# A change to a kernel

A Trainium2 kernel in raw Bass. Each change is traced through the code before it is run; then its result is given, and at the end why.

## The inputs

From the reference program:

~~~python
kernel_name = 'mk_gnn_resnorm_d4_gnn_r16_01fff4'
~~~

The reference program's inputs, by name, type and shape:

~~~text
x: float32 [6250, 128]
src: int32 [100000]
dst: int32 [100000]
edge_attr_3: float32 [100000, 3]
edge_weight: float32 [100000]
L0_gnn_W_att_w: float32 [128, 128]
L0_gnn_W_att_b: float32 [128]
L0_gnn_W1_w: float32 [128, 128]
L0_gnn_W1_b: float32 [128]
L0_gnn_W2_w: float32 [128, 128]
L0_gnn_W2_b: float32 [128]
L0_gnn_a: float32 [256, 1]
L1_gnn_Wq: float32 [128, 128]
L1_gnn_Wk: float32 [128, 128]
L1_gnn_Wv: float32 [128, 128]
L1_gnn_We: float32 [3, 4]
L1_gnn_Wo: float32 [128, 128]
L1_gnn_bo: float32 [128]
L1_gnn_Wm: float32 [256, 128]
L1_gnn_bm: float32 [128]
L2_gnn_We1: float32 [256, 64]
L2_gnn_be1: float32 [64]
L2_gnn_We2: float32 [64, 64]
L2_gnn_be2: float32 [64]
L2_gnn_Wn1: float32 [192, 128]
L2_gnn_bn1: float32 [128]
L2_gnn_Wn2: float32 [128, 128]
L2_gnn_bn2: float32 [128]
L3_gnn_W1: float32 [128, 128]
L3_gnn_b1: float32 [128]
L3_gnn_W2: float32 [128, 128]
L3_gnn_b2: float32 [128]
~~~

## The kernel

This version passes the check below. Parts that the changes do not touch are left out, as marked.

~~~python
import concourse.bass as bass
from concourse import mybir
from contextlib import ExitStack
F32 = mybir.dt.float32
BF16 = mybir.dt.bfloat16
I32 = mybir.dt.int32
U32 = mybir.dt.uint32
ALU = mybir.AluOpType
ACT = mybir.ActivationFunctionType
AX = mybir.AxisListType
P = 128
D = 128
N, E = 6250, 100000
ET = -(-E // P)
BT = 4
NT = -(-N // (P * BT)) * BT
NB = NT // BT
NP = NT * P
G = 4
RING = 4
USED = -(-N // P)
STEPS = -(-(ET + USED - 1) // (G * RING)) * G * RING
GROUPS = STEPS // G
ITERS = GROUPS // RING
SB = -(-STEPS // P)
COLS = SB * P
# ... lines 27 to 33 left out
AW = 132
H, HD = 4, 32
# ... lines 36 to 45 left out
class Chain:
    def __init__(self, eng, sem, base=0):
        self.eng, self.sem, self.base, self.n = eng, sem, base, 0
    def __call__(self, instruction):
        self.n += 1
        return instruction.then_inc(self.sem, 1)
    def wait(self):
        self.eng.wait_ge(self.sem, self.base + self.n)
# ... lines 54 to 63 left out
def build(nc, x, edge_i, edge_f, W_att_w, W_att_b, W1_w, W1_b, W2_w, W2_b, a_vec,
# ... lines 65 to 67 left out
    with ctx:
# ... lines 69 to 71 left out
        def sem(name, early_only=True):
            if early_only and early_sems is not None:
                early_sems.append(early.enter_context(nc.semaphore(name)))
                return early_sems[-1]
            return ctx.enter_context(nc.semaphore(name))
        def dram(name, shape):
            return nc.dram_tensor(name, shape, F32, kind="Internal").ap()
        t0 = dram("table_attention", [NP, 2 * D])
# ... lines 80 to 89 left out
        xs = sb("x_nodes", [P, NT, D])
# ... lines 91 to 93 left out
        arena = sb("arena", [P, NT * 3 * D // 2 + RING * G * 2 * D])
# ... lines 95 to 102 left out
        src_t = sb("src_t", [P, COLS], I32)
        dst_score = look[:, :, :].rearrange("p t c -> p (t c)")
# ... lines 105 to 126 left out
        ident = sb("ident", [P, P])
# ... lines 128 to 137 left out
        w_in = sb("w_in", [P, 3, D])
        a2 = sb("a2", [P, 2])
        ab = sb("ab", [P, 1])
        w0 = sb("w0", [P, AW])
        wad = sb("wad", [P, 4])
        b0 = sb("b0", [P, AW])
        w2T = sb("w2T", [P, D])
# ... lines 145 to 147 left out
        web = sb("web", [P, 3 * H])
# ... lines 149 to 158 left out
        wn2 = sb("wn2", [P, D])
        bn2b = sb("bn2b", [P, D])
        wg1 = sb("wg1", [P, D])
        wg2 = sb("wg2", [P, D])
        bg1c = sb("bg1c", [P, 1])
# ... lines 164 to 170 stand in the diff
        stat = sb("stat", [P, BT, 8])
        mv = sb("mv", [P, BT, 2])
        rs = sb("rs", [P, NT, 2 * H])
        top = sb("top", [1, 4])
        kv_row = ew[0:1, 0:ET]
        last_i = key[0:1, 0:ET].bitcast(I32)
# ... lines 177 to 183 stand in the diff
        keys = accf[:, 0:ET]
        one_row = accf[:, ET:2 * ET]
        src_f = accf[:, 2 * ET:2 * ET + COLS]
        attr = [hot[:, :, :, :].rearrange("p a b c -> p (a b c)").bitcast(F32)[:, 0:COLS],
                hotT[:, :, :].rearrange("p a b -> p (a b)").bitcast(F32)[:, 0:COLS],
                wide[:, :, :, :].rearrange("p a b c -> p (a b c)")[:, 0:COLS]]
        ok_row = wide[:, :, :, :].rearrange("p a b c -> p (a b c)")[:, COLS:2 * COLS]
# ... lines 191 to 203 left out
        bank = [pair[n // 2][:, (n % 2) * 512:(n % 2 + 1) * 512] for n in range(8)]
        tile_rows = ringf[:, 0:2 * COLS].bitcast(I32).rearrange("p (b e r) -> p b e r", b=SB, e=2)
# ... lines 206 to 221 left out
        rounds = sem("gather_rounds", False)
        gathered = [sem(f"gathered{g}", False) for g in range(RING)]
        conv_gathered = [sem(f"conv_gathered{g}", False) for g in range(CRING)]
        conv_count = [0] * CRING
        slots_out = sem("slots_out", False)
        gcount = [0]
        v, s_, t_, q_ = nc.vector, nc.scalar, nc.tensor, nc.gpsimd
        loaded_dst, loaded_w, loaded_x = sem("loaded_dst"), sem("loaded_w"), sem("loaded_x")
        iota_made, const_made = sem("iota_made"), sem("const_made")
        prep_v = sem("prep_vector")
        node_out, steps_got, keys_done, tiles_done = sem("node_out"), sem("steps_got"), sem("keys_done"), sem("tiles_done")
        rows_ready, rows_T, rows_kept = sem("rows_ready"), sem("rows_T"), sem("rows_kept")
        w_T, scratch_used, node_in = sem("w_T"), sem("scratch_used"), sem("node_in")
        tile_row_done, keys_T = sem("tile_row_done"), sem("keys_T")
# ... lines 236 to 241 stand in the diff
            def _(sp):
                with nc.allow_non_contiguous_dma(reason="last dst of each tile, columns of biases"):
                    sp.dma_start(last_i[:, :], edge_i[:, 2 * P - 1:2 * P].rearrange("t one -> one t")).then_inc(loaded_dst, 16)
                    def w(dst, src):
                        NW[0] += 16
# ... lines 247 to 258 stand in the diff
                    w(wq[:, :], Wq)
                    row(web[:, :], We.rearrange("c h -> (c h)"))
                    w(wo[:, :], Wo)
                    w(boc[:, :], bo.rearrange("(o one) -> o one", one=1))
                    w(wm[:, :, :], Wm.rearrange("(c p) o -> p c o", p=P))
                    row(bmb[:, :], bm)
# ... lines 265 to 271 left out
                    w(bn1c[:, :], bn1.rearrange("(o one) -> o one", one=1))
                    w(wn2[:, :], Wn2)
                    row(bn2b[:, :], bn2)
                    w(wg1[:, :], G1)
# ... lines 276 to 286 stand in the diff
                    sp.wait_ge(node_out, 16)
# ... lines 288 to 293 stand in the diff
                sp.wait_ge(slots_out, 16)
                sp.wait_ge(t0_filled, 16)
            @block.gpsimd
            def _(pool):
                q_.iota(iota_i[:, :], pattern=[[1, P]], base=0, channel_multiplier=0).then_inc(iota_made, 1)
                q_.iota(part_i[:, :], pattern=[[P, SB]], base=0, channel_multiplier=1).then_inc(iota_made, 1)
                q_.iota(src_i[0:1, 0:ET], pattern=[[1, ET]], base=0, channel_multiplier=0).then_inc(iota_made, 1)
                q_.memset(ident[:, :], 0.0).then_inc(iota_made, 1)
                q_.memset(pick_last[:, :], 0.0).then_inc(iota_made, 1)
# ... lines 303 to 308 left out
                for b in range(SB):
                    at = bass.IndirectOffsetOnAxis(ap=put_i[:, :, :].rearrange("p a b -> p (a b)")[:, b:b + 1].bitcast(U32), axis=0)
                    q_.indirect_dma_start(got_i[:, b, :], None, edge_i, at).then_inc(steps_got, 16)
                    q_.indirect_dma_start(got_f[:, b, :], None, edge_f, at).then_inc(steps_got, 16)
# ... lines 313 to 315 left out
            def _(dve):
                ch = Chain(dve, prep_v)
                v.memset(tile_rows[:, :, 0, :], 0)
                v.memset(tile_rows[:, :, 1, :], PAD_DST).then_inc(rows_cleared, 1)
# ... lines 320 to 334 left out
                v.tensor_add(kv_row[:, :], kv_row[:, :], junk[0:1, :, :].rearrange("p a b -> p (a b)")[:, 0:ET]).then_inc(tile_row_done, 1)
# ... lines 336 to 352 left out
                for m in (8 * CSLOTS, 4 * CSLOTS, 2 * CSLOTS, CSLOTS):
                    ch.wait()
                    ch(v.tensor_scalar(out=small[:, 3, SB:2 * SB], in0=slot, scalar1=float(m), scalar2=float(-m), op0=ALU.is_ge, op1=ALU.mult))
                    ch.wait()
# ... lines 357 to 362 stand in the diff
                ch(v.tensor_scalar(out=small[:, 0, 0:SB], in0=small[:, 2, 0:SB], scalar1=float(NT - 1), scalar2=None, op0=ALU.min))
                ch.wait()
                v.tensor_copy(part_i[:, :], small[:, 0, 0:SB]).then_inc(tiles_done, 1)
# ... lines 366 to 372 stand in the diff
                ch(v.tensor_scalar(out=pad_key, in0=tile_rows[:, :, 1, :], scalar1=float(1 << KEY_BITS), scalar2=KEY_PAD, op0=ALU.is_ge, op1=ALU.mult))
                ch(v.tensor_copy(sign_i[:, :], part[:, 0:1]))
                ch(v.memset(key[:, COLS:SORT], KEY_PAD))
                ch(v.tensor_scalar(out=part1[:, :], in0=part[:, :], scalar1=1.0, scalar2=None, op0=ALU.add))
                ch.wait()
                ch(v.tensor_tensor(out=keys_i, in0=keys_i, in1=tile_rows[:, :, 1, :], op=ALU.bitwise_or))
# ... lines 379 to 388 left out
                dve.wait_ge(steps_got, 32 * SB)
                ch(v.tensor_copy(got_if, got_i))
                ch.wait()
                for b in range(SB):
# ... lines 393 to 400 stand in the diff
                    ch(v.tensor_copy(rel[:, at], c0[:, P:2 * P]))
                    ch(v.tensor_copy(ew[:, at], c0[:, 2 * P:3 * P]))
                    ch(v.tensor_copy(attr[0][:, at], c0[:, 3 * P:4 * P]))
                    ch(v.tensor_copy(attr[1][:, at], c1[:, 0:P]))
                    v.tensor_copy(attr[2][:, at], c1[:, P:2 * P]).then_inc(rows_kept, 1)
                dve.wait_ge(rows_kept, SB)
# ... lines 407 to 409 left out
                ch(v.tensor_scalar(out=ok_row, in0=rel[:, :], scalar1=0.0, scalar2=None, op0=ALU.is_ge))
                ch.wait()
                ch(v.scalar_tensor_tensor(out=ok_row, in0=rel[:, :], scalar=float(P), in1=ok_row, op0=ALU.is_lt, op1=ALU.mult))
                ch.wait()
# ... lines 414 to 430 stand in the diff
                pe.wait_ge(tile_row_done, 1)
# ... lines 432 to 438 stand in the diff
                t_.matmul(bank[5][:, 2:4], ab[:, 0:1].to_broadcast([P, P]), a2[:, :], start=True, stop=True).then_inc(w_T, 1)
                pe.wait_ge(tiles_ready, 1)
# ... lines 441 to 457 stand in the diff
            return a.rearrange("p a b -> p (a b)")
        def arrived(eng, i, g):
            eng.wait_ge(gathered[g], 16 * G * (gcount[0] + i + 1))
        def place(k, g, placed, *columns):
            for now, every in columns + ((idx_now, src_i),):
                last = s_.copy(now[:, g * G:(g + 1) * G], every[:, bass.ds(k * G, G)])
            last.then_inc(placed, 1)
        def gather(pool, i, g, past, table, width, placed):
# ... lines 466 to 470 left out
            pool.sem_inc(rounds, 1)
# ... lines 472 to 492 left out
        def norm_stats(ch, y, var):
            ch.eng.sem_inc(rounds, 1)
# ... lines 495 to 497 left out
            ch.eng.sem_inc(rounds, 1)
# ... lines 499 to 507 left out
        def normalize(act, b, y, outs, factors_made):
            act.wait_ge(factors_made, b + 1)
            for u in range(BT):
                last = s_.activation(outs[u], y[:, u, :], ACT.Identity, scale=stat[:, u, 6:7], bias=stat[:, u, 7:8])
            return last
# ... lines 513 to 583 stand in the diff
        (sort_rows, sort_T, sort_kept, sort_written, sort_last, sort_lastB, sort_steps, sort_rel, sort_relT, sort_slots, sort_nodes,
         sort_out) = (sem(f"sort_{n}") for n in (
             "rows", "T", "kept", "written", "last", "last_spread", "steps", "rel", "rel_T", "slots", "nodes", "out"))
        sort_got = sem("sort_got", False)
        sort_rows_out = sem("sort_rows_out")
        rel_out = junk[:, 1, :].bitcast(BF16)[:, 0:COLS]
# ... lines 590 to 593 left out
        with nc.Block() as block:
            @block.vector
            def _(dve):
                regs = node_regs(dve, "l0_node", RING)
                now_at = [0]
                def sorting():
# ... lines 600 to 619 left out
                    def turn():
                        ch.wait()
                        turned.append((now_at[0], now, then))
                        dve.sem_inc(sort_rows, 1)
# ... lines 624 to 701 left out
                    v.tensor_tensor(out=then.rearrange("q (b p) -> q b p", **by_block), in0=last_i.rearrange("q (b p) -> q b p", **by_block),
                                    in1=iota[:, 1:1 + SORT // P].unsqueeze(2).to_broadcast([P, SORT // P, P]), op=ALU.add).then_inc(sort_last, 1)
# ... lines 704 to 757 left out
                def step(i, g, past, left):
                    k = i * RING + g
                    ch = Chain(dve, l0_v, 2 * k)
                    add = back(*later(i, g, -2)) if past >= 2 else lambda u: None
# ... lines 762 to 781 left out
                def back(i, g):
                    k = i * RING + g
                    nodes = nodes_of(dve, regs, g)
                    def add(u):
# ... lines 786 to 791 left out
                        v.tensor_add(here, here, bank[2 * (g % 2) + u // 2][:, (u % 2) * AW:(u % 2) * AW + D + 2]).then_inc(l0_acc[u], 1)
# ... lines 793 to 801 left out
                dve.sem_inc(l0_acc[G - 1], 2)
                load_nodes(dve, regs, 0, 0)
                unrolled(step_and_load)
                for g in range(RING - 2, RING):
                    add = back(ITERS - 1, g)
                    for u in range(G):
                        add(u)
                late["gathered"] = True
# ... lines 810 to 816 stand in the diff
                for b in range(SB):
                    at = bass.IndirectOffsetOnAxis(ap=put_i[:, :, :].rearrange("p a b -> p (a b)")[:, b:b + 1].bitcast(U32), axis=0)
                    q_.indirect_dma_start(key[:, b * P:(b + 1) * P], None, sorted_dram, at).then_inc(sort_got, 16)
            @block.sync
            def _(sp):
                sp.wait_ge(sort_rows, len(turned))
                sp.dma_start(sorted_dram.rearrange("(p t) e -> p (t e)", p=P), turned[-1][1]).then_inc(sort_written, 16)
                with nc.allow_non_contiguous_dma(reason="step tables"):
                    sp.wait_ge(sort_nodes, 1)
                    sp.dma_start(step2_node_dram.rearrange("(b p) -> p b", p=P), part_i[:, :]).then_inc(sort_out, 16)
                    sp.wait_ge(sort_slots, 1)
                    sp.dma_start(step2_slot_dram.rearrange("(b p) -> p b", p=P), slot_i[:, :]).then_inc(sort_out, 16)
                sp.wait_ge(sort_rows_out, 1)
                sp.dma_start(rel2_dram.rearrange("(b p e) -> p b e", p=P, b=SB), rel_out.rearrange("p (b e) -> p b e", b=SB)).then_inc(sort_out, 16)
                sp.wait_ge(sort_out, 48)
            @block.scalar
            def _(act):
                turns = {at: (n, columns) for n, (at, _, columns) in enumerate(turned)}
                def keep_turned(n, columns):
                    for h in range(2):
                        act.wait_ge(sort_T, 2 * n + h + 1)
                        s_.copy(columns[:, h * 512:(h + 1) * 512], bank[4 + h]).then_inc(sort_kept, 1)
# ... lines 839 to 857 left out
            def _(pe):
                turns = {at: (n, rows) for n, (at, rows, _) in enumerate(turned)}
                def turn(n, rows):
                    pe.wait_ge(sort_rows, n + 1)
                    for b in range(SORT // P):
                        last = t_.transpose(pair[2][:, b * P:(b + 1) * P], rows[:, b * P:(b + 1) * P], ident[:, :])
                        if b % 4 == 3:
                            last.then_inc(sort_T, 1)
# ... lines 866 to 889 left out
        (n1_hn, n1_c, n1_mixed, n1_prod, n1_prodT, n1_prodT_kept, n1_mm, n1_xn, n1_xnT, n1_xnT_kept, n1_kv_mm, n1_q_mm, n1_kv_kept, n1_q0,
         n1_cx, t1_out, t1_free, n1_copied, n1_v, n1_deg, n1_dis, n1_var, n1_std) = (sem(f"n1_{n}") for n in (
             "hn", "c", "mixed", "prod", "prodT", "prodT_kept", "mm", "xn", "xnT", "xnT_kept", "kv_mm", "q_mm", "kv_kept", "q0",
             "c_x", "t1_out", "t1_free", "copied", "vector", "deg", "dis", "var", "std"))
        n1_factors = sem("n1_factors")
        N1 = 2 + NORM
        with nc.Block() as block:
            @block.vector
            def _(dve):
# ... lines 899 to 907 left out
                def batch(b, past, left):
# ... lines 909 to 912 left out
                    v.tensor_tensor(out=flat(tY), in0=bank[1][:, :], in1=flat(tC), op=ALU.add).then_inc(n1_mixed, 1)
# ... lines 914 to 942 left out
            def _(pe):
                def turn(b):
                    pe.wait_ge(n1_prod, b + 1)
                    for u in range(BT):
                        last = t_.transpose(bank[0][:, u * P:(u + 1) * P], tB[:, u, :], ident[:, :])
                    last.then_inc(n1_prodT, 1)
# ... lines 949 to 953 left out
                def project(b):
# ... lines 955 to 983 left out
            def _(act):
                def front(b):
                    act.wait_ge(n1_prodT, b + 1)
                    s_.copy(rT[:, 0, :], bank[0][:, :]).then_inc(n1_prodT_kept, 1)
# ... lines 988 to 991 left out
                def keys_values(b):
# ... lines 993 to 995 left out
                    s_.copy(flat(tKV[:, 2:4, :]), bank[4][:, :]).then_inc(n1_kv_kept, 1)
                def batch(b, past, left):
# ... lines 998 to 1003 left out
                    normalize(act, b, xs[:, tiles(b), :], [tN[:, u, :] for u in range(BT)], n1_factors).then_inc(n1_xn, 1)
# ... lines 1005 to 1009 left out
                    s_.copy(rT[:, 1, :], bank[2][:, :]).then_inc(n1_xnT_kept, 1)
                act.sem_inc(n1_kv_kept, 1)
# ... lines 1012 to 1019 left out
            def _(pool):
                def front(b, before=True):
# ... lines 1022 to 1024 left out
                    pool.sem_inc(rounds, 1)
                    q_.tensor_tensor(out=tC, in0=tA, in1=xs[:, tiles(b), :], op=ALU.add).then_inc(n1_cx, 1)
                    pool.wait_ge(n1_cx, b + 1)
                    q_.tensor_tensor(out=tC, in0=tC, in1=b2[:, :].unsqueeze(1).to_broadcast([P, BT, D]), op=ALU.add).then_inc(n1_c, 1)
                def batch(b, past, left):
# ... lines 1030 to 1032 left out
                    pool.sem_inc(rounds, 1)
                    q_.tensor_copy(xs[:, tiles(b), :], tN).then_inc(n1_copied, 1)
                pool.sem_inc(n1_copied, 1)
# ... lines 1036 to 1039 left out
            def _(sp):
                sp.sem_inc(t1_free, 1)
                with sp.Fori(0, NB) as b:
                    sp.wait_ge(n1_kv_kept, b + 2)
                    sp.dma_start(t1.rearrange("(t p) c -> p t c", p=P)[:, tiles(b), :], tKV).then_inc(t1_out, 16)
                    sp.wait_ge(t1_out, 16 * b + 16)
                    sp.sem_inc(t1_free, 1)
        (l1_placed, l1_away, l1_hot, l1_hotT, l1_hot_kept, l1_q, l1_gm, l1_gmT, l1_top, l1_topB, l1_neg, l1_p, l1_wide, l1_sum,
         l1_v) = (sem(f"l1_{n}") for n in (
             "placed", "away", "hot", "hotT", "hot_kept", "query", "group_max", "group_max_T", "top", "top_spread", "neg_top", "prob",
             "wide", "sum", "vector"))
        l1_acc = [sem(f"l1_acc{u}") for u in range(G)]
        TR, QB, MB, SUM = bank[0], (bank[1], bank[2]), bank[3], 4
        with nc.Block() as block:
            @block.gpsimd
            def _(pool):
                pool.wait_ge(t1_out, 16 * NB)
                edge_rounds(pool, lambda i, g, past, left: gather(pool, i, g, past, t1, 2 * D, l1_placed))
            @block.scalar
            def _(act):
# ... lines 1060 to 1064 left out
                def far_away(i, g, past):
# ... lines 1066 to 1069 left out
                    for u in range(G):
                        last = s_.activation(away[:, u * P:(u + 1) * P], iota[:, :], ACT.Abs, scale=-1.0,
                                             bias=rel_now[:, g * G + u:g * G + u + 1])
                    last.then_inc(l1_away, 1)
                def one_hot(i, g, past):
# ... lines 1075 to 1078 left out
                    s_.activation(flat(hotf[:, g, :, :]), away, ACT.Relu, scale=-1.0, bias=1.0).then_inc(l1_hot, 1)
# ... lines 1080 to 1082 left out
                def weights(i, g):
                    act.wait_ge(l1_neg, i * RING + g + 1)
                    s_.activation(wide[:, g, :, D:AW], lg[:, g, 1, :].rearrange("p (u h) -> p u h", u=G), ACT.Exp,
                                  bias=small[:, g, 1:2])
                    s_.activation(small[:, g, 2:3], small[:, (g - 1) % RING, 1:2], ACT.Exp, scale=-1.0,
                                  bias=small[:, g, 1:2]).then_inc(l1_p, 1)
# ... lines 1089 to 1109 left out
            def _(pe):
                regs = node_regs(pe, "l1_q")
                def turn(i, g):
                    pe.wait_ge(l1_hot, i * RING + g + 1)
                    for u in range(G):
                        last = t_.transpose(TR[:, u * P:(u + 1) * P], hotf[:, g, u, :], ident[:, :])
                    last.then_inc(l1_hotT, 1)
# ... lines 1117 to 1151 left out
            def _(dve):
                regs = node_regs(dve, "l1_node")
                L1 = 5
                def add(i, g, u, nodes):
# ... lines 1156 to 1224 left out
            def _(sp):
                for used in early_sems[0::4]:
                    sp.sem_clear(used)
            @block.scalar
            def _(act):
                for used in early_sems[1::4]:
                    act.sem_clear(used)
            @block.vector
            def _(dve):
                for used in early_sems[2::4]:
                    dve.sem_clear(used)
            @block.tensor
            def _(pe):
                for used in early_sems[3::4]:
                    pe.sem_clear(used)
# ... lines 1240 to 1250 left out
        with nc.Block() as block:
# ... lines 1252 to 1331 left out
            def _(pe):
                def turn(b):
                    pe.wait_ge(n2_staged, b + 1)
                    for u in range(BT):
                        last = t_.transpose(bank[2][:, u * P:(u + 1) * P], tX[:, u, :], ident[:, :])
                    last.then_inc(n2_xT, 1)
                    pe.wait_ge(n2_agg, b + 1)
                    for u in range(BT):
                        last = t_.transpose(bank[0][:, u * P:(u + 1) * P], tB[:, u, :], ident[:, :])
                    last.then_inc(n2_aggT, 1)
                def project(b):
                    pe.wait_ge(n2_aggT_kept, b + 1)
                    t_.matmul(bank[1][:, :], wo[:, :], rT[:, 0, :], start=True, stop=True).then_inc(n2_o_mm, 1)
# ... lines 1345 to 1438 left out
            def _(sp):
                sp.dma_start(step2_node, step2_node_dram[0:STEPS].rearrange("(one s) -> one s", one=1)).then_inc(n2_rows, 16)
                sp.dma_start(step2_slot, step2_slot_dram[0:STEPS].rearrange("(one s) -> one s", one=1)).then_inc(n2_rows, 16)
                sp.sem_inc(t2_free, 1)
                with sp.Fori(0, NB) as b:
                    sp.wait_ge(n2_e_kept, b + 1)
                    sp.dma_start(t2.rearrange("(t p) c -> p t c", p=P)[:, tiles(b), :], tT2).then_inc(t2_out, 16)
                    sp.wait_ge(t2_out, 16 * b + 16)
                    sp.sem_inc(t2_free, 1)
                sp.wait_ge(n2_rows, 32)
# ... lines 1449 to 1467 left out
        with nc.Block() as block:
# ... lines 1469 to 1471 left out
            def _(pool):
                def step(i, g, k):
                    pool.wait_ge(l2_placed, from_group(k, LAG))
                    landed(pool, i, g, k)
                    pool.sem_inc(rounds, 1)
                    for u in range(CG):
                        slot = g * CG + u
                        q_.indirect_dma_start(mlp_ring[:, slot * EH:(slot + 1) * EH], None, t2, bass.IndirectOffsetOnAxis(
                            ap=idx_now[:, slot:slot + 1].bitcast(U32), axis=0)).then_inc(conv_gathered[g], 16)
                pool.wait_ge(t2_out, 16 * NB)
                conv_rounds(pool, step, CTILE_GROUPS)
            @block.sync
            def _(sp):
                def rows(k, n):
                    sp.dma_start(rel_rows[:, n, :], rel2_dram[bass.ds(k * CG * P, 2 * CG * P)].partition_broadcast(P)).then_inc(l2_rel_in[n], 16)
                for n in range(2):
                    rows(2 * n, n)
                with sp.Fori(1, CSTEP_GROUPS // 4) as i:
                    for n in range(2):
                        sp.wait_ge(l2_hotT, i * 4 + 2 * n - 2)
                        rows(i * 4 + 2 * n, n)
# ... lines 1493 to 1526 left out
            def _(pe):
# ... lines 1528 to 1538 left out
                def turn(k, g):
                    pe.wait_ge(l2_s1, k + 1)
                    at_least(pe, l2_s1T_kept, k, 0)
                    pe.sem_inc(rounds, 1)
                    for u in range(CG // 2):
                        at = slice(u * P, (u + 1) * P)
                        last = t_.transpose(ST[:, at], junk[:, g % 2, at], ident[:, :])
                    last.then_inc(l2_s1T, 1)
# ... lines 1547 to 1580 left out
            def _(dve):
                first = [dve.alloc_register(f"l2_node{g}") for g in range(2)]
# ... lines 1583 to 1604 left out
                def add(k, g):
# ... lines 1606 to 1636 left out
            def _(sp):
                with sp.Fori(0, NB) as b:
                    sp.wait_ge(n3_t_kept, b + 1)
                    sp.dma_start(t3.rearrange("(t p) c -> p t c", p=P)[:, tiles(b), :], tab[:, tiles(b), 0:D]).then_inc(t3_out, 16)
                sp.wait_ge(slots_out, 16)
                sp.dma_start(step_slot, step_slot_dram[0:STEPS].rearrange("(one s) -> one s", one=1)).then_inc(n3_slots, 16)
                sp.wait_ge(t3_out, 16 * NB)
                sp.wait_ge(n3_slots, 16)
# ... lines 1645 to 1773 left out
        def convolution(name, table, table_out):
            placed, hot_made, summed, added = (sem(f"{name}_{n}") for n in ("placed", "hot", "sum", "acc"))
            with nc.Block() as block:
# ... lines 1777 to 1831 left out
                def _(dve):
                    first = [dve.alloc_register(f"{name}_node{g}") for g in range(2)]
# ... lines 1834 to 1878 left out
            def _(pe):
                with pe.Fori(0, NB) as b:
                    pe.wait_ge(n4_r, b + 1)
                    for u in range(BT):
                        last = t_.transpose(bank[0][:, u * P:(u + 1) * P], tB[:, u, :], ident[:, :])
                    last.then_inc(n4_rT, 1)
                    pe.wait_ge(n4_rT_kept, b + 1)
                    pe.wait_ge(n4_kept, b + 1)
                    for u in range(BT):
                        last = t_.matmul(bank[1][:, u * P:(u + 1) * P], rT[:, 0, u * P:(u + 1) * P], wg2[:, :], start=True, stop=True)
                    last.then_inc(n4_mm, 1)
            @block.scalar
            def _(act):
                with act.Fori(0, NB) as b:
                    act.wait_ge(n4_rT, b + 1)
                    s_.activation(rT[:, 0, :], bank[0][:, :], ACT.Relu, bias=bg1c[:, 0:1]).then_inc(n4_rT_kept, 1)
            @block.gpsimd
            def _(pool):
                pool.wait_ge(n4_own, NB)
                q_.memset(acc_all[:, :, :], 0.0)
            @block.sync
            def _(sp):
                sp.sem_inc(n4_kept, 1)
                with sp.Fori(0, NB) as b:
                    sp.wait_ge(n4_kept, b + 2)
                    sp.dma_start(t4.rearrange("(t p) c -> p t c", p=P)[:, tiles(b), :], tab[:, tiles(b), 0:D]).then_inc(t4_out, 16)
                sp.wait_ge(t4_out, 16 * NB)
# ... lines 1906 to 1931 left out
            def _(act):
                def batch(b, past, left):
                    if past:
                        act.wait_ge(n5_done, b)
                    root(act, b, n5_var, n5_std)
                    normalize(act, b, xs[:, tiles(b), :], [flat(tab[:, bass.ds(b * BT + u, 1), 0:D]) for u in range(BT)],
                              n5_factors).then_inc(n5_done, 1)
                batch_rounds(act, batch)
            @block.gpsimd
            def _(pool):
                def front(b):
                    q_.tensor_tensor(out=tC, in0=xs[:, tiles(b), :], in1=bg2[:, :].unsqueeze(1).to_broadcast([P, BT, D]),
                                     op=ALU.add).then_inc(n5_c, 1)
                def batch(b, past, left):
                    if left:
                        pool.wait_ge(n5_var, b + 1)
                        pool.sem_inc(rounds, 1)
                        front(b + 1)
                front(0)
                batch_rounds(pool, batch)
            @block.sync
            def _(sp):
                with sp.Fori(0, NB) as b:
                    sp.wait_ge(n5_done, b + 1)
                    sp.dma_start(out.rearrange("(t p) c -> p t c", p=P)[:, tiles(b), :], tab[:, tiles(b), 0:D]).then_inc(n5_out, 16)
                sp.wait_ge(n5_out, 16 * NB)
# ... lines 1958 to 1972 left out
              "edge_i": _np.concatenate([tiled(a["src"], 0), tiled(a["dst"], PAD_DST)], axis=1),
# ... lines 1974 to 1982 left out
~~~

## The check

Each version is built for the chip and then run in the instruction-level simulator with its race detector on. The run must end, and the outputs must be finite and agree with the reference within bounds. A version can fail by a data race, a semaphore race, a deadlock, NaN or inf, wrong values, a read of memory that it has not written, or a refusal by the build. The simulator fills memory that was never written with NaN and refuses most reads of bytes that still belong to an earlier tile.

## Change 1, to the kernel above

~~~diff
--- before.py
+++ after.py
@@ -164,7 +164,8 @@
         bg2 = sb("bg2", [P, D])
         ringf = ring[:, :, :].rearrange("p a b -> p (a b)")
         tA, tB, tC, tX, tN, tY = (ringf[:, n * BT * D:(n + 1) * BT * D].rearrange("p (t d) -> p t d", t=BT) for n in range(6))
-        tT0 = ringf[:, 6 * BT * D:6 * BT * D + BT * AW].rearrange("p (t c) -> p t c", t=BT)
+        T0_AT = 3 * COLS
+        tT0 = [ringf[:, T0_AT + n * BT * AW:T0_AT + (n + 1) * BT * AW].rearrange("p (t c) -> p t c", t=BT) for n in range(2)]
         tT2 = ringf[:, 6 * BT * D:6 * BT * D + BT * EH].rearrange("p (t c) -> p t c", t=BT)
         tKV = ringf[:, 6 * BT * D:8 * BT * D].rearrange("p (t d) -> p t d", t=BT)
         rT = hotf[:, :, :, :].rearrange("p a b c -> p a (b c)")
@@ -177,7 +178,7 @@
         tabf = tab[:, :, :].rearrange("p t c -> p (t c)")
         got_f = tabf[:, 0:SB * 4 * P].rearrange("p (b c) -> p b c", b=SB)
         lookf = look[:, :, :].rearrange("p t c -> p (t c)")
-        got_if = lookf[:, COLS:COLS + SB * 2 * P].rearrange("p (b c) -> p b c", b=SB)
+        got_if = arena[:, NT * D:NT * D + SB * 2 * P].rearrange("p (b c) -> p b c", b=SB)
         got_i = tabf[:, SB * 4 * P:SB * 6 * P].bitcast(I32).rearrange("p (b c) -> p b c", b=SB)
         bias = tabf[:, 0:COLS * H].rearrange("p (s h) -> p s h", h=H)
         accf = acc[:, :, :].rearrange("p t c -> p (t c)")
@@ -236,6 +237,11 @@
         sort_v, pick_made, t0_filled = sem("sort_vector"), sem("pick_made"), sem("t0_filled")
         rows_cleared, loaded_tiles, slots_done, tiles_ready, tiles_T = (
             sem("rows_cleared"), sem("loaded_tiles"), sem("slots_done"), sem("tiles_ready"), sem("tiles_T"))
+        tiles_kept = sem("tiles_kept")
+        loaded_first, w0_made = sem("loaded_first"), sem("w0_made")
+        x_T, xT_kept, t0_mm, t0_kept, score_mm, score_kept = (
+            sem(f"n0_{n}") for n in ("x_T", "xT_kept", "t0_mm", "t0_kept", "score_mm", "score_kept"))
+        t0_out = [sem(f"n0_t0_out{n}") for n in range(2)]
         NW = [0]
         with nc.Block() as block:
             @block.sync
@@ -247,12 +253,19 @@
                         sp.dma_start(dst, src).then_inc(loaded_w, 16)
                     def row(dst, vec):
                         w(dst, vec.partition_broadcast(P))
-                    w(w_in[:, 0, :], W_att_w)
-                    w(w_in[:, 1, :], W1_w)
-                    w(w_in[:, 2, :], W2_w)
-                    w(a2[:, :], a_vec.rearrange("(c o) one -> o (c one)", c=2))
-                    w(ab[:, :], W_att_b.rearrange("(o one) -> o one", one=1))
-                    row(b0[:, 0:D], W1_b)
+                    def first(dst, src):
+                        sp.dma_start(dst, src).then_inc(loaded_first, 16)
+                    sp.wait_ge(rows_cleared, 1)
+                    for b in range(SB):
+                        n = min(P, ET - b * P)
+                        sp.dma_start(tile_rows[0:n, b, :, :].rearrange("p e r -> p (e r)"), edge_i[b * P:b * P + n, :]).then_inc(loaded_tiles, 16)
+                    first(w_in[:, 0, :], W_att_w)
+                    first(w_in[:, 1, :], W1_w)
+                    first(w_in[:, 2, :], W2_w)
+                    first(a2[:, :], a_vec.rearrange("(c o) one -> o (c one)", c=2))
+                    first(ab[:, :], W_att_b.rearrange("(o one) -> o one", one=1))
+                    first(b0[:, 0:D], W1_b.partition_broadcast(P))
+                    sp.dma_start(xs[:, :, :], x.rearrange("(t p) d -> p t d", p=P)).then_inc(loaded_x, 16)
                     row(b2[:, :], W2_b)
                     w(wkv[:, 0:D], Wk)
                     w(wkv[:, D:2 * D], Wv)
@@ -276,11 +289,6 @@
                     w(wg2[:, :], G2)
                     w(bg1c[:, :], g1b.rearrange("(o one) -> o one", one=1))
                     row(bg2[:, :], g2b)
-                    sp.dma_start(xs[:, :, :], x.rearrange("(t p) d -> p t d", p=P)).then_inc(loaded_x, 16)
-                    sp.wait_ge(rows_cleared, 1)
-                    for b in range(SB):
-                        n = min(P, ET - b * P)
-                        sp.dma_start(tile_rows[0:n, b, :, :].rearrange("p e r -> p (e r)"), edge_i[b * P:b * P + n, :]).then_inc(loaded_tiles, 16)
                     sp.dma_start(t0[:, AW:2 * D], x[:, AW - D:D]).then_inc(t0_filled, 16)
                     sp.wait_ge(tiles_done, 1)
                     sp.dma_start(step_node_dram.rearrange("(b p) -> p b", p=P), part_i[:, :]).then_inc(node_out, 16)
@@ -288,6 +296,11 @@
                     sp.dma_start(step_node[:, :], step_node_dram.rearrange("(one s) -> one s", one=1)).then_inc(node_in, 16)
                     sp.wait_ge(slots_done, 1)
                     sp.dma_start(step_slot_dram.rearrange("(b p) -> p b", p=P), slot_i[:, :]).then_inc(slots_out, 16)
+                for b in range(NB):
+                    sp.wait_ge(t0_kept, b + 1)
+                    sp.dma_start(t0.rearrange("(t p) c -> p t c", p=P)[:, b * BT:(b + 1) * BT, 0:AW], tT0[b % 2]).then_inc(t0_out[b % 2], 16)
+                sp.wait_ge(t0_out[0], 16 * ((NB + 1) // 2))
+                sp.wait_ge(t0_out[1], 16 * (NB // 2))
                 sp.wait_ge(loaded_x, 16)
                 sp.wait_ge(loaded_w, NW[0])
                 sp.wait_ge(node_in, 16)
@@ -357,6 +370,19 @@
                     ch(v.tensor_add(slot, slot, small[:, 3, SB:2 * SB]))
                 ch.wait()
                 v.tensor_copy(slot_i[:, :], slot).then_inc(slots_done, 1)
+                ch(v.memset(b0[:, D:D + 1], 1.0))
+                ch(v.memset(b0[:, D + 2:AW], 0.0))
+                ch(v.memset(w0[:, D:AW], 0.0))
+                ch.wait()
+                dve.wait_ge(w_T, 1)
+                ch(v.tensor_copy(w0[:, 0:D], bank[4][:, 0:D]))
+                ch(v.tensor_copy(w2T[:, :], bank[4][:, D:2 * D]))
+                ch(v.tensor_copy(w0[:, D + 1:D + 2], bank[5][:, 0:1]))
+                ch(v.tensor_copy(wad[:, 0:1], bank[5][:, 1:2]))
+                ch(v.tensor_copy(b0[:, D + 1:D + 2], bank[5][:, 2:3]))
+                ch(v.tensor_copy(wad[:, 1:2], bank[5][:, 3:4]))
+                ch.wait()
+                dve.sem_inc(w0_made, 1)
                 dve.wait_ge(loaded_tiles, 16 * SB)
                 v.tensor_copy(tile_rows_f.rearrange("p (b r) -> p b r", b=SB), tile_rows[:, :, 0, :]).then_inc(tiles_ready, 1)
                 ch.wait()
@@ -366,7 +392,7 @@
                 ch(v.tensor_scalar(out=small[:, 3, 0:SB], in0=small[:, 2, 0:SB], scalar1=float(P), scalar2=None, op0=ALU.mult))
                 dve.wait_ge(tiles_T, 1)
                 ch(v.tensor_copy(src_t[:, 0:512], bank[6][:, :]))
-                ch(v.tensor_copy(src_t[:, 512:COLS], bank[7][:, 0:COLS - 512]))
+                v.tensor_copy(src_t[:, 512:COLS], bank[7][:, 0:COLS - 512]).then_inc(tiles_kept, 1)
                 keys_i = key[:, 0:COLS].bitcast(I32).rearrange("p (b r) -> p b r", b=SB)
                 ch(v.tensor_scalar(out=keys_i, in0=tile_rows[:, :, 0, :], scalar1=KEY_BITS, scalar2=KEY_TOP,
                                    op0=ALU.logical_shift_left, op1=ALU.bitwise_or))
@@ -393,8 +419,17 @@
                     last = v.tensor_scalar(out=got_if[:, b, P:2 * P], in0=got_if[:, b, P:2 * P],
                                            scalar1=small[:, 3, b:b + 1], scalar2=None, op0=ALU.subtract)
                 last.then_inc(rows_ready, 1)
+                def t0_rows(b):
+                    dve.wait_ge(t0_mm, b + 1)
+                    if b >= 2:
+                        dve.wait_ge(t0_out[b % 2], 16 * (b // 2))
+                    for j in range(2):
+                        last = v.tensor_add(tT0[b % 2][:, 2 * j:2 * j + 2, :], bank[5 + j][:, 0:2 * AW].rearrange("p (t c) -> p t c", t=2),
+                                            b0[:, :].unsqueeze(1).to_broadcast([P, 2, AW]))
+                    last.then_inc(t0_kept, 1)
                 for b in range(SB):
                     at = slice(b * P, (b + 1) * P)
+                    t0_rows(b)
                     dve.wait_ge(rows_T, b + 1)
                     c0, c1 = bank[2 * (b % 2)], bank[2 * (b % 2) + 1]
                     ch(v.tensor_copy(src_f[:, at], c0[:, 0:P]))
@@ -414,17 +449,21 @@
                 ch(v.tensor_scalar(out=ok_row, in0=ok_row, scalar1=-1.0, scalar2=BIG, op0=ALU.add, op1=ALU.mult))
                 ch(v.memset(neg_max[:, :], BIG))
                 v.memset(top[:, :], -BIG).then_inc(scratch_used, 1)
-                ch(v.memset(b0[:, D:D + 1], 1.0))
-                ch(v.memset(b0[:, D + 2:AW], 0.0))
-                ch(v.memset(w0[:, D:AW], 0.0))
-                ch.wait()
-                dve.wait_ge(w_T, 1)
-                ch(v.tensor_copy(w0[:, 0:D], bank[4][:, 0:D]))
-                ch(v.tensor_copy(w2T[:, :], bank[4][:, D:2 * D]))
-                ch(v.tensor_copy(w0[:, D + 1:D + 2], bank[5][:, 0:1]))
-                ch(v.tensor_copy(wad[:, 0:1], bank[5][:, 1:2]))
-                ch(v.tensor_copy(b0[:, D + 1:D + 2], bank[5][:, 2:3]))
-                ch(v.tensor_copy(wad[:, 1:2], bank[5][:, 3:4]))
+                t0_rows(SB)
+                t0_rows(SB + 1)
+                dve.wait_ge(loaded_w, NW[0])
+                ch.wait()
+                b = SB + 2
+                for c in range(3):
+                    for h in range(H):
+                        if c:
+                            ch.wait()
+                        ch(v.scalar_tensor_tensor(out=bias[:, 0:STEPS, h], in0=attr[c][:, 0:STEPS], scalar=web[:, c * H + h:c * H + h + 1],
+                                                  in1=bias[:, 0:STEPS, h] if c else ok_row[:, 0:STEPS], op0=ALU.mult, op1=ALU.add))
+                        if h % 2 and b < NB:
+                            t0_rows(b)
+                            b += 1
+                assert b == NB
                 ch.wait()
             @block.tensor
             def _(pe):
@@ -432,7 +471,7 @@
                 t_.matmul(bank[0][:, 0:512], ones[0:1, :], kv_row[:, 0:512], start=True, stop=True)
                 t_.matmul(bank[1][:, 0:ET - 512], ones[0:1, :], kv_row[:, 512:ET], start=True, stop=True).then_inc(keys_T, 1)
                 pe.wait_ge(const_made, 1)
-                pe.wait_ge(loaded_w, NW[0])
+                pe.wait_ge(loaded_first, 16 * 6)
                 t_.transpose(bank[4][:, 0:D], w_in[:, 1, :], ident[:, :])
                 t_.transpose(bank[4][:, D:2 * D], w_in[:, 2, :], ident[:, :])
                 t_.matmul(bank[5][:, 0:2], w_in[:, 0, :], a2[:, :], start=True, stop=True)
@@ -441,17 +480,54 @@
                 for b in range(SB):
                     last = t_.transpose(bank[6 + b // 4][:, b % 4 * P:(b % 4 + 1) * P], tile_rows_f[:, b * P:(b + 1) * P], ident[:, :])
                 last.then_inc(tiles_T, 1)
-                pe.wait_ge(rows_ready, 1)
-                for b in range(SB):
+                def turn(b):
+                    if b:
+                        pe.wait_ge(xT_kept, b)
+                    for u in range(BT):
+                        last = t_.transpose(bank[4][:, u * P:(u + 1) * P], xs[:, b * BT + u, :], ident[:, :])
+                    last.then_inc(x_T, 1)
+                def project(b):
+                    pe.wait_ge(xT_kept, b + 1)
+                    if b:
+                        pe.wait_ge(t0_kept, b)
+                    for u in range(BT):
+                        last = t_.matmul(bank[5 + u // 2][:, (u % 2) * AW:(u % 2 + 1) * AW],
+                                         rT[:, b % 2, u * P:(u + 1) * P], w0[:, :], start=True, stop=True)
+                    last.then_inc(t0_mm, 1)
+                def score(b):
+                    if b:
+                        pe.wait_ge(score_kept, b)
+                    t_.matmul(bank[7][:, :], wad[:, 0:1].to_broadcast([P, P]), rT[:, b % 2, :], start=True, stop=True).then_inc(score_mm, 1)
+                pe.wait_ge(w0_made, 1)
+                pe.wait_ge(tiles_kept, 1)
+                pe.wait_ge(loaded_x, 16)
+                turn(0)
+                for b in range(NB):
+                    project(b)
+                    if b + 1 < NB:
+                        turn(b + 1)
+                    score(b)
+                    if b < SB:
+                        if b == 0:
+                            pe.wait_ge(rows_ready, 1)
+                        if b >= 2:
+                            pe.wait_ge(rows_kept, b - 1)
+                        c0, c1 = bank[2 * (b % 2)], bank[2 * (b % 2) + 1]
+                        t_.transpose(c0[:, 0:P], got_if[:, b, 0:P], ident[:, :])
+                        t_.transpose(c0[:, P:2 * P], got_if[:, b, P:2 * P], ident[:, :])
+                        t_.transpose(c0[:, 2 * P:3 * P], got_f[:, b, 0:P], ident[:, :])
+                        t_.transpose(c0[:, 3 * P:4 * P], got_f[:, b, P:2 * P], ident[:, :])
+                        t_.transpose(c1[:, 0:P], got_f[:, b, 2 * P:3 * P], ident[:, :])
+                        t_.transpose(c1[:, P:2 * P], got_f[:, b, 3 * P:4 * P], ident[:, :]).then_inc(rows_T, 1)
+            @block.scalar
+            def _(act):
+                for b in range(NB):
+                    act.wait_ge(x_T, b + 1)
                     if b >= 2:
-                        pe.wait_ge(rows_kept, b - 1)
-                    c0, c1 = bank[2 * (b % 2)], bank[2 * (b % 2) + 1]
-                    t_.transpose(c0[:, 0:P], got_if[:, b, 0:P], ident[:, :])
-                    t_.transpose(c0[:, P:2 * P], got_if[:, b, P:2 * P], ident[:, :])
-                    t_.transpose(c0[:, 2 * P:3 * P], got_f[:, b, 0:P], ident[:, :])
-                    t_.transpose(c0[:, 3 * P:4 * P], got_f[:, b, P:2 * P], ident[:, :])
-                    t_.transpose(c1[:, 0:P], got_f[:, b, 2 * P:3 * P], ident[:, :])
-                    t_.transpose(c1[:, P:2 * P], got_f[:, b, 3 * P:4 * P], ident[:, :]).then_inc(rows_T, 1)
+                        act.wait_ge(score_mm, b - 1)
+                    s_.copy(rT[:, b % 2, :], bank[4][:, :]).then_inc(xT_kept, 1)
+                    act.wait_ge(score_mm, b + 1)
+                    s_.activation(dst_score[:, b * BT * P:(b + 1) * BT * P], bank[7][:, :], ACT.Identity, bias=wad[:, 1:2]).then_inc(score_kept, 1)
         def tiles(b):
             return bass.ds(b * BT, BT)
         def flat(a):
@@ -513,71 +589,6 @@
         def root(act, b, var, std):
             act.wait_ge(var, b + 1)
             s_.activation(stat[:, :, 6], mv[:, :, 1], ACT.Sqrt, bias=eps[:, 0:1]).then_inc(std, 1)
-        x_staged, x_T, xT_kept, t0_mm, t0_kept, score_mm, t0_out, t0_free, n0_v = (
-            sem(f"n0_{n}") for n in ("x_staged", "x_T", "xT_kept", "t0_mm", "t0_kept", "score_mm", "t0_out", "t0_free", "vector"))
-        SHARE = -(-STEPS // NB)
-        assert SHARE * NB <= COLS
-        with nc.Block() as block:
-            @block.gpsimd
-            def _(pool):
-                pool.sem_inc(x_T, 1)
-                with pool.Fori(0, NB) as b:
-                    pool.wait_ge(x_T, b + 1)
-                    pool.sem_inc(rounds, 1)
-                    q_.tensor_copy(tX[:, :, :], xs[:, tiles(b), :]).then_inc(x_staged, 1)
-            @block.tensor
-            def _(pe):
-                with pe.Fori(0, NB) as b:
-                    pe.wait_ge(x_staged, b + 1)
-                    for u in range(BT):
-                        last = t_.transpose(bank[0][:, u * P:(u + 1) * P], tX[:, u, :], ident[:, :])
-                    last.then_inc(x_T, 1)
-                    pe.wait_ge(xT_kept, b + 1)
-                    pe.wait_ge(t0_kept, b + 1)
-                    for u in range(BT):
-                        last = t_.matmul(bank[1 + u // 2][:, (u % 2) * AW:(u % 2 + 1) * AW],
-                                         rT[:, 0, u * P:(u + 1) * P], w0[:, :], start=True, stop=True)
-                    last.then_inc(t0_mm, 1)
-                    t_.matmul(bank[3][:, :], wad[:, 0:1].to_broadcast([P, P]), rT[:, 0, :], start=True, stop=True).then_inc(score_mm, 1)
-            @block.scalar
-            def _(act):
-                with act.Fori(0, NB) as b:
-                    act.wait_ge(x_T, b + 2)
-                    s_.copy(rT[:, 0, :], bank[0][:, :]).then_inc(xT_kept, 1)
-                    act.wait_ge(score_mm, b + 1)
-                    s_.activation(dst_score[:, bass.ds(b * BT * P, BT * P)], bank[3][:, :], ACT.Identity, bias=wad[:, 1:2])
-            @block.vector
-            def _(dve):
-                def biases(b):
-                    ch = Chain(dve, n0_v, 3 * H * b)
-                    cols = bass.ds(b * SHARE, SHARE)
-                    for h in range(H):
-                        ch(v.scalar_tensor_tensor(out=bias[:, cols, h], in0=attr[0][:, cols], scalar=web[:, h:h + 1],
-                                                  in1=ok_row[:, cols], op0=ALU.mult, op1=ALU.add))
-                    for c in (1, 2):
-                        ch.wait()
-                        for h in range(H):
-                            ch(v.scalar_tensor_tensor(out=bias[:, cols, h], in0=attr[c][:, cols],
-                                                      scalar=web[:, c * H + h:c * H + h + 1],
-                                                      in1=bias[:, cols, h], op0=ALU.mult, op1=ALU.add))
-                dve.sem_inc(t0_kept, 1)
-                with dve.Fori(0, NB) as b:
-                    dve.wait_ge(t0_mm, b + 1)
-                    dve.wait_ge(t0_free, b + 1)
-                    for j in range(2):
-                        last = v.tensor_add(tT0[:, 2 * j:2 * j + 2, :],
-                                            bank[1 + j][:, 0:2 * AW].rearrange("p (t c) -> p t c", t=2),
-                                            b0[:, :].unsqueeze(1).to_broadcast([P, 2, AW]))
-                    last.then_inc(t0_kept, 1)
-                    biases(b)
-            @block.sync
-            def _(sp):
-                sp.sem_inc(t0_free, 1)
-                with sp.Fori(0, NB) as b:
-                    sp.wait_ge(t0_kept, b + 2)
-                    sp.dma_start(t0.rearrange("(t p) c -> p t c", p=P)[:, tiles(b), 0:AW], tT0[:, :, :]).then_inc(t0_out, 16)
-                    sp.wait_ge(t0_out, 16 * b + 16)
-                    sp.sem_inc(t0_free, 1)
         l0_placed, l0_logit, l0_wide, l0_sum, l0_v, l0_p = (
             sem(f"l0_{n}") for n in ("placed", "logit", "wide", "sum", "vector", "prob"))
         l0_acc = [sem(f"l0_acc{u}") for u in range(G)]
@@ -810,7 +821,8 @@
                 next(sort, None)
             @block.gpsimd
             def _(pool):
-                pool.wait_ge(t0_out, 16 * NB)
+                pool.wait_ge(t0_out[0], 16 * ((NB + 1) // 2))
+                pool.wait_ge(t0_out[1], 16 * (NB // 2))
                 edge_rounds(pool, lambda i, g, past, left: gather(pool, i, g, past, t0, D + 2, l0_placed))
                 pool.wait_ge(sort_steps, 1)
                 pool.wait_ge(sort_written, 16)
~~~

### Trace

**Step 1. The hunks in order.**
- Views: `tT0` becomes two tiles in `ringf` from `T0_AT = 3 * COLS`. `got_if` moves from `lookf` to `arena[:, NT * D:...]`.
- Semaphores: adds `tiles_kept`, `loaded_first`, `w0_made`, six `n0_` names and a pair `t0_out`.
- SP: tile rows, six first weights and `xs` load early. The `t0` stores and their waits join this block.
- DVE: `w0`, `b0`, `wad`, `w2T` are made earlier. `tiles_kept` sits on the second `src_t` copy. `t0_rows` is interleaved, and the bias work is unrolled.
- PE: waits `loaded_first`; runs `turn`, `project`, `score` on banks 4, 5, 6, 7, with row transposes on banks 0 to 3.
- ACT: new program writing `rT` and `dst_score`.
- The old n0 block goes; the pool waits on both `t0_out` semaphores.

**Step 2. Sizes.** NT = 52, NB = 13, ET = 782, STEPS = 832, SB = 7, COLS = 896. `tT0` starts at 2688 and each tile is 4·132 = 528 columns, so it ends at 3744. `tKV` already reaches 8·512 = 4096 in the same `ringf`, so the pair fits. `tile_rows` uses 0 to 1792, below 2688. `got_if` is 1792 columns from 6656, ending at 8448 inside an arena of 9984 + 4096 = 14080 columns. The views cut from the arena are in lines left out.

**Step 3. Do the early loads still reach their readers?** `first` is called six times, and PE waits `loaded_first, 16 * 6`, the full count. DVE reads `b0[:, 0:D]` without waiting on that semaphore, but it waits `w_T, 1`, which PE raises only after the load wait. The memsets of `b0` touch columns from 128 up and the DMA 0 to 127, so no bytes are shared. `web` still counts in `loaded_w`; DVE now has `dve.wait_ge(loaded_w, NW[0])` before the bias loop. The sync function is traced before the DVE one, so `NW[0]` is final there.

**Step 4. Does the earlier `w_T` wait on DVE make a cycle?** PE raises `w_T` after `tile_row_done`, `const_made` and `loaded_first`, and before it waits `tiles_ready`. `tile_row_done` is raised earlier on DVE. The maker of `const_made` is left out, but the old PE needed it before `tiles_T`, and DVE waited on `tiles_T` a few printed lines after the new spot with no `const_made` among them. SP reaches the first loads after `rows_cleared`, raised by DVE's second memset. No cycle.

**Step 5. PSUM reuse at the start.** `turn(0)` writes bank 4, held by the weight transposes: DVE copies them out, runs `ch.wait()` and `dve.sem_inc(w0_made, 1)`, and PE waits that. Banks 6 and 7 held the tile transposes; `tiles_kept` rides on the bank 7 copy. Is the bank 6 copy covered? The Trainium skill's PSUM page calls the VectorE queue strict FIFO, so the later copy's completion follows the earlier one. Bank 5 is covered by `w0_made`.

**Step 6. PE and ACT, b = 0.** PE `turn(0)` gives `x_T` = 1. ACT copies to `rT[:, 0]`, `xT_kept` = 1. `project(0)` waits 1 and writes banks 5 and 6. `turn(1)` waits `xT_kept` ≥ 1, so bank 4 has been read. `score(0)` writes bank 7; ACT waits `score_mm` 1 and raises `score_kept`. For b = 2, ACT waits `score_mm` ≥ 1 before overwriting `rT[:, 0]`; `score(0)` is then done, and `project(0)` preceded it in PE order. `score(2)` waits `score_kept` ≥ 2. For b = 12, `turn(13)` is skipped and ACT runs exactly 13 trips.

**Step 7. PE against DVE and SP.** `project(1)` waits `t0_kept` ≥ 1, from `t0_rows(0)`, which DVE runs after `rows_ready`. PE waits `rows_ready` only after `score(0)`, and DVE needs nothing of the new PE work before raising it. In trip b, DVE takes `t0_rows(b)` and then `rows_T` b+1; PE issues `project(b)` and then those transposes. At b = 2, PE asks `rows_kept` ≥ 1, already given by DVE trip 0. `t0_rows(2)` waits `t0_out[0]` ≥ 16, the DMA of b = 0. SP reaches it after `tiles_done`, `slots_done` and `node_out`, all raised by DVE work before `rows_ready`. At b = 12 the wait is 96, six even DMAs. The final waits are 16·7 = 112 and 16·6 = 96, matching seven even and six odd trips.

Could two DMAs on one `t0_out` mix their counts? The DMA of b = 2 needs `t0_kept` 3, and DVE raises that only after the first full 16. They never overlap in flight.

**Step 8. Bias loop.** Twelve trips; `h % 2` holds on six. b starts at 9 and advances four times to 13, so `assert b == NB` holds. For c = 0, `ok_row` is ready through `ch.wait()`; for c of 1 or 2 a `ch.wait()` precedes each update, so each read of `bias` follows its write. `bias` spans `tabf` 0 to 3584, where `got_f` lay; the last transposes precede `rows_T` 7, which DVE has waited. The old loop covered 13·64 = 832 columns, the same as `0:STEPS`.

**Step 9. Early writes into shared buffers.** ACT now writes `dst_score`, a view of `look`, while row preparation still runs. That would destroy `got_if` at its old place; the move to `arena` from column 6656 separates them if `look` does not cover that range. The definition is left out. The printed `tabf` users of the preparation end at column 5376, so even with a `tab` laid from the arena's start they would miss the new range. Another tenant of `lookf[:, 0:COLS]` or `hotf` during preparation cannot be seen in the printed lines. `rT[:, 1]` is columns 512 to 1023 of `hotf`; `attr` names `hot`, `hotT` and `wide`, not `hotf`.

**Step 10. Removed waits.** Gone with the block are `x_staged`, `t0_free`, `n0_v` and the pool staging through `tX`. PE reads `xs` directly after `loaded_x, 16`. The store's buffer release is replaced by the `t0_out` pair. The second `src_t` copy left the chain; later chained DVE instructions complete after it, so a later `ch.wait()` still implies it. Operands are legal: `t0_rows` has one PSUM input, the pool touches no PSUM, and matmul outputs fit their banks (264 columns in 5 and 6). Semaphores grow by two, 9 to 11; the total is not printed.

**Step 11. Weighing.** Every new handshake balances and no printed line shows a fault. The riskiest new access is ACT's early write of `dst_score` beside live preparation data; the `got_if` move closes the visible conflict, and `score_kept` and `t0_out` close the reuse. The remaining doubt is unseen aliasing, which would show as a data race or as wrong values. The forecast is a pass.

Verdict before the run: it passes the check (chance of passing: 73 in 100).

### Result

The version passed the check. It also gave the right result on a Trainium2 chip.

## Why change 1 passed

A near version failed with a semaphore race:

~~~text
SemaphoreRace: DVE (I-317) waits for semaphore $153 n0_t0_out >= 16, which can be met by SP (I-99) (incremented it to 16) and also by SP (I-101) (incremented it to 32): on hardware the wait may pass after either.
~~~

From that version to this one:

~~~diff
--- before.py
+++ after.py
@@ -240,6 +240,7 @@
         tiles_kept = sem("tiles_kept")
         loaded_first, w0_made = sem("loaded_first"), sem("w0_made")
-        x_T, xT_kept, t0_mm, t0_kept, score_mm, score_kept, t0_out, n0_v = (
-            sem(f"n0_{n}") for n in ("x_T", "xT_kept", "t0_mm", "t0_kept", "score_mm", "score_kept", "t0_out", "vector"))
+        x_T, xT_kept, t0_mm, t0_kept, score_mm, score_kept = (
+            sem(f"n0_{n}") for n in ("x_T", "xT_kept", "t0_mm", "t0_kept", "score_mm", "score_kept"))
+        t0_out = [sem(f"n0_t0_out{n}") for n in range(2)]
         NW = [0]
         with nc.Block() as block:
@@ -298,6 +299,7 @@
                 for b in range(NB):
                     sp.wait_ge(t0_kept, b + 1)
-                    sp.dma_start(t0.rearrange("(t p) c -> p t c", p=P)[:, b * BT:(b + 1) * BT, 0:AW], tT0[b % 2]).then_inc(t0_out, 16)
-                sp.wait_ge(t0_out, 16 * NB)
+                    sp.dma_start(t0.rearrange("(t p) c -> p t c", p=P)[:, b * BT:(b + 1) * BT, 0:AW], tT0[b % 2]).then_inc(t0_out[b % 2], 16)
+                sp.wait_ge(t0_out[0], 16 * ((NB + 1) // 2))
+                sp.wait_ge(t0_out[1], 16 * (NB // 2))
                 sp.wait_ge(loaded_x, 16)
                 sp.wait_ge(loaded_w, NW[0])
@@ -421,5 +423,5 @@
                     dve.wait_ge(t0_mm, b + 1)
                     if b >= 2:
-                        dve.wait_ge(t0_out, 16 * (b - 1))
+                        dve.wait_ge(t0_out[b % 2], 16 * (b // 2))
                     for j in range(2):
                         last = v.tensor_add(tT0[b % 2][:, 2 * j:2 * j + 2, :], bank[5 + j][:, 0:2 * AW].rearrange("p (t c) -> p t c", t=2),
@@ -820,5 +822,6 @@
             @block.gpsimd
             def _(pool):
-                pool.wait_ge(t0_out, 16 * NB)
+                pool.wait_ge(t0_out[0], 16 * ((NB + 1) // 2))
+                pool.wait_ge(t0_out[1], 16 * (NB // 2))
                 edge_rounds(pool, lambda i, g, past, left: gather(pool, i, g, past, t0, D + 2, l0_placed))
                 pool.wait_ge(sort_steps, 1)
~~~

The easiest place to break was the reuse of the two `tT0` tiles while their stores are in flight. SP issues the store of b after `t0_kept` b + 1 only; it does not wait for the earlier store. So the stores of b = 0 and b = 1 can be in flight together.

In the near version both raised one `t0_out`, and `t0_rows(2)` waited `16 * (b - 1)` = 16. The message says that SP (I-99) or SP (I-101) can meet that wait; likely these are the stores of b = 0 and b = 1. The Trainium skill's DMA page gives the rule: a semaphore shared by two DMAs in flight can fill from the other's increments, so each in-flight buffer needs its own. DVE could then overwrite `tT0[0]` while its store still reads it.

Here `dve.wait_ge(t0_out[b % 2], 16 * (b // 2))` counts only stores of the same tile. The store of b = 2 needs `t0_kept` 3, raised after `t0_out[0]` reached 16, so two stores on one semaphore never overlap. Final counts are 16·7 = 112 and 16·6 = 96, as both SP and the pool wait.

The trace in hindsight. The forecast was right. Step 7 decided it: it asked whether two DMAs on one `t0_out` could mix counts and closed that with `t0_kept` 3 behind the first full 16. Its sums hold: 96 at b = 12, then 112 and 96.

Step 7 is false in one clause: `node_out` is not raised by DVE work but by SP's own DMA of `part_i`, which follows `tiles_done`; its conclusion stands. Step 10's "Semaphores grow by two, 9 to 11" holds. The diff removes nine names and adds `tiles_kept`, `loaded_first`, `w0_made`, six `n0_` names and two `t0_out`: eleven names in place of nine.

Steps 2 and 9 rest partly on left-out lines: the views of `arena`, `look`, `tab` and `hotf`. The pass settles those aliasing doubts for the checked run, and the build settles the semaphore total.

To carry over. When a store loop is changed to two alternating tiles with stores in flight together, and a wait is for one tile's store alone, check that each tile has its own DMA semaphore and that a tile's next store cannot be issued before its previous full count was waited for.
